# A change to a kernel

A Trainium2 kernel in raw Bass. Each change is traced through the code before it is run; then its result is given, and at the end why.

## The inputs

From the reference program:

~~~python
kernel_name = 'mk_adaln_d1_jaxref_r4_6c6e47'
_drawn_inputs = setup_inputs
def setup_inputs(seed: int=0):
    np.random.seed(seed)
    _w = jnp.asarray
    def _L0_attn_setup():
        import jax, jax.numpy as jnp
        import numpy as np
        D_MODEL = 256
        N_HEADS = 16
        HEAD_DIM = D_MODEL // N_HEADS
        NEG_INF = jnp.float32(-1e+30)
        def _alibi_causal_mask(S, dtype):
            q = jnp.arange(S)[:, None]
            k = jnp.arange(S)[None, :]
            return jnp.where(k <= q, -(q - k).astype(dtype), NEG_INF)
        key = jax.random.key(seed)
        ks = jax.random.split(key, 5)
        B, S, D = (4, 512, D_MODEL)
        scale = 1.0 / np.sqrt(D)
        x = jax.random.normal(ks[0], (B, S, D), dtype=jnp.float32)
        w_qkv = jax.random.normal(ks[1], (3 * D, D), dtype=jnp.float32) * scale
        b_qkv = jnp.zeros((3 * D,), dtype=jnp.float32)
        w_out = jax.random.normal(ks[2], (D, D), dtype=jnp.float32) * scale
        b_out = jnp.zeros((D,), dtype=jnp.float32)
        return {'x': x, 'w_qkv': w_qkv, 'b_qkv': b_qkv, 'w_out': w_out, 'b_out': b_out}
    _L0_attn_in = _L0_attn_setup()
    def _L0_ffn_setup():
        import jax, jax.numpy as jnp
        import numpy as np
        TOP_P = 0.3
        key = jax.random.key(seed)
        k1, k2, k3, k4 = jax.random.split(key, 4)
        B, S, D, H, E = (4, 1024, 256, 256, 8)
        x = jax.random.normal(k1, (B, S, D), dtype=jnp.float32)
        gate_W = jax.random.normal(k2, (E, D), dtype=jnp.float32) / np.float32(np.sqrt(D))
        expert_W = jax.random.normal(k3, (E, H, D), dtype=jnp.float32) / np.float32(np.sqrt(D))
        out_W = jax.random.normal(k4, (D, H), dtype=jnp.float32) / np.float32(np.sqrt(H))
        return {'x': x, 'gate_W': gate_W, 'expert_W': expert_W, 'out_W': out_W}
    _L0_ffn_in = _L0_ffn_setup()
    _L0_c = _w((lambda *s: np.random.randn(*s).astype(np.float32) * 0.05)(32, 256))
    _L0_wmod = _w((lambda *s: np.random.randn(*s).astype(np.float32) * 0.05)(256, 6 * 256) * 256 ** (-0.5))
    _d = {'L0_attn_x': _L0_attn_in['x'], 'L0_attn_w_qkv': _L0_attn_in['w_qkv'], 'L0_attn_b_qkv': _L0_attn_in['b_qkv'], 'L0_attn_w_out': _L0_attn_in['w_out'], 'L0_attn_b_out': _L0_attn_in['b_out'], 'L0_ffn_gate_W': _L0_ffn_in['gate_W'], 'L0_ffn_expert_W': _L0_ffn_in['expert_W'], 'L0_ffn_out_W': _L0_ffn_in['out_W'], 'L0_c': _L0_c, 'L0_wmod': _L0_wmod}
    _x0 = _d['L0_attn_x']
    _d['L0_attn_x'] = jax.random.normal(jax.random.fold_in(jax.random.key(seed), 1), (32, 512, 256), dtype=_x0.dtype)
    del _x0
    return _d
def setup_inputs(seed=0):
    import zlib
    import numpy as np
    out = dict(_drawn_inputs(seed))
    spreads = {'L0_attn_b_qkv': (0.0, 0.294), 'L0_attn_b_out': (0.0, 0.32)}
    factors = {}
    for name, (base, spread) in spreads.items():
        noise = np.random.default_rng([zlib.crc32(name.encode()), seed]).standard_normal(out[name].shape)
        drawn = base * np.exp(spread * noise) if base else spread * noise
        out[name] = jnp.asarray(drawn.astype(out[name].dtype))
    for name, factor in factors.items():
        out[name] = (out[name] * factor).astype(out[name].dtype)
    return out
~~~

## The kernel

This version passes the check below. Parts that the changes do not touch are left out, as marked.

~~~python
from contextlib import ExitStack
import numpy as np
import concourse.bass as bass
from concourse import mybir
F32 = mybir.dt.float32
F16 = mybir.dt.float16
BF16 = mybir.dt.bfloat16
ALU = mybir.AluOpType
ACT = mybir.ActivationFunctionType
AX = mybir.AxisListType
P = 128
WS = 16.0
FS = 4 * WS * WS
QONE = 64.0
EPS = 1e-5
TOP_P = 0.3
SLOTS = 16
PE_AT = {
    0: [(0, "out", 0, -2), (3, "ta", 0, 1)],
    1: [(0, "out", 1, -2), (3, "mt", 1, 0)],
    2: [(0, "ta", 1, 1), (2, "pv", 3, -1)],
    3: [],
# ... lines 23 to 35 left out
BANK = {("ta", 0): 1, ("ta", 1): 0, ("mt", 1): 1, ("qk", 0): 1, ("qk", 1): 0, ("t2", 0): 1, ("t2", 1): 0,
# ... lines 37 to 39 left out
ACT_AT = {
# ... lines 41 to 45 left out
    5: [(2, "negm", 2, 0)],
    6: [(0, "vst", 0, 1), (1, "gate_exp", 0, -2)],
    7: [(0, "ou", 0, 0), (1, "qk_hi", 2, 1), (2, "z0", 0, -2)],
    8: [(3, "negm", 3, 0)],
# ... lines 50 to 53 left out
    13: [(0, "z0", 3, -2)],
    14: [(0, "vst", 1, 1), (2, "negm", 0, 1), (3, "ou", 2, 0)],
}
DVE_AT = {
    0: [(0, "rmax", 1, 0), (0, "ot", 0, -2), (3, "bn_c", 0, -2), (3, "ot", 1, -2)],
    1: [(3, "bn_c", 1, -2)],
    2: [(1, "bn_c", 2, -2), (1, "bn_c", 3, -2), (2, "ag_c", 0, -2)],
# ... lines 61 to 63 left out
    7: [(3, "bn_a", 0, 2), (3, "bn_a", 1, 2), (3, "rmax", 3, 0)],
    8: [(0, "qk_lo", 2, 1), (0, "zs", 0, -2)],
    10: [(0, "qk_lo", 3, 1), (1, "bn_a", 2, 2), (2, "zs", 1, -2), (2, "bn_a", 3, 2)],
    11: [(0, "ag_a", 0, 2)],
    12: [(3, "zs", 2, -2)],
    13: [(1, "zs", 3, -2), (1, "rmax", 0, 1)],
}
POOL_AT = {
# ... lines 72 to 77 left out
SP_AT = {
# ... lines 79 to 87 left out
C_LOADS, M_LOADS, W_LOADS = 2, 2, 9
SILU, SILU_T, MOD, GAIN, WO_P, OW_T, WEIGHTS, ROWS = 3, 5, 9, 16, 18, 21, 31, 37
PE_SILU_T, PE_MOD, PE_TURNED, PE_MOE = 1, 2, 3, 4
HALF = 64
PARTS = 48
MX_ROWS = 49
ST_ROWS = 50
STACK_DMAS = 4
NEG = -1e30
def build(nc, x, w_qkv, b_qkv, w_out, b_out, gate_w, expert_w, out_w, cond, wmod,
          ident_d, mask_d, kaug_d, qaug_d, out):
    NB, S, D = x.shape
    H, HD = 16, 16
    QT = S // P
    DC = D // P
    E = gate_w.shape[0]
    HP = H // 2
    assert (S, D, QT, DC) == (512, 256, 4, 2) and E == 8
    ctx = ExitStack()
    with ctx:
        def sb(name, shape, dt):
            return ctx.enter_context(nc.sbuf_tensor(name, shape, dt))
        def sem(name):
            return ctx.enter_context(nc.semaphore(name))
        def dram(name, shape, dt):
            return nc.dram_tensor(name, shape, dt, kind="Internal").ap()
        ps = ctx.enter_context(nc.psum_tensor("ps", [P, 8, 512], F32))
        ST, MX, MISC = 0, 3, 6
# ... lines 116 to 126 left out
        bv = sb("bv", [P, DC], F32)
        modT = sb("modT", [P, NB, 8], F32)
        qs = sb("qs", [P, HP, S], F16)
        kz = sb("kz", [P, HP, S], F16)
        prob = sb("prob", [P, 8, 10 * P], F32)
        va = sb("va", [P, QT, H, 32], F32)
        vst = sb("vst", [P, QT, D], F32)
        mxp = sb("mxp", [P, 2, 4, 16], F32)
        mxt = sb("mxt", [P, 4, 16], F32)
# ... lines 136 to 158 left out
        gb_bc = sb("gb_bc", [P, D], F32)
        ot = sb("ot", [P, QT, D], F32)
        x1 = sb("x1", [P, QT, D], F32)
        xn_c = sb("xn_c", [P, QT, D], F32)
# ... lines 163 to 169 left out
        hl_c = sb("hl_c", [P, DC, S], F16)
        gmax = sb("gmax", [P, QT], F32)
        gsub = sb("gsub", [P, QT, E], F32)
        gexp = sb("gexp", [P, QT, E], F32)
# ... lines 174 to 180 left out
        z0 = sb("z0", [P, QT, D], F32)
        zs = sb("zs", [P, QT, D], F32)
        zg = sb("zg", [P, QT, D], F32)
        res = sb("res", [P, QT, D], F32)
# ... lines 185 to 187 left out
        def lend(rows, *dims):
            size = int(np.prod(dims))
            got = spare[0:rows, taken[0]:taken[0] + size]
            taken[0] += size
            if len(dims) == 2:
                got = got.rearrange("p (a b) -> p a b", a=dims[0])
            if len(dims) == 3:
                got = got.rearrange("p (a b c) -> p a b c", a=dims[0], b=dims[1])
            return got
# ... lines 197 to 202 left out
        bv_rep = lend(P, DC, NB)
        wo_f = vst[:, 2:4, :]
        m_nat = om[:].rearrange("p a b -> p (a b)")[:, 0:4 * P + 4 * HALF]
        ow_t = vst[:, 0:2, :]
        qk_d = dram("qk_d", [2, 2, P, 3, S], F16)
        ou_d = dram("ou_d", [4 * P, S], F32)
# ... lines 209 to 212 left out
        def sm(name):
            if name not in s:
                s[name] = sem(name)
            return s[name]
# ... lines 217 to 229 left out
        def wait(eng, name, value):
            if value > 0:
                eng.wait_ge(s[name], value)
        READ = {"ta": ("hha_ready", 2), "qk": ("qk_lo", 4), "mt": ("nm_ready", 4), "t2": ("hhc_ready", 2),
                "gate": ("gate_step", 8), "moe": ("zs_ready", 4), "v": ("v_evicted", 2), "out": ("ot_ready", 2),
                "pv": ("ou_ready", 4)}
        def live(b):
            return 0 <= b < NB
        def iterations(eng, one, first=-2):
            for i in range(first, NB + 2):
                one(i)
        early = ("load_a", "bn_a", "ag_a", "norm_a")
        def play(i, t, table, steps, part=None):
            for place in range(4):
                for at, name, n, off in table.get(t, []):
                    if at == place and live(i + off) and not (name in early and i + off == 0):
                        steps[name](i + off, n)
                if part is not None and place < 3:
                    part(i, t, place)
        SIDE = [(t, name, n, off) for t in range(SLOTS) for at, name, n, off in sorted(PE_AT.get(t, []), key=lambda x: x[0])]
        def before(name, n, b):
            at = [k for k, x in enumerate(SIDE) if x[1:3] == (name, n)][0]
            i = b - SIDE[at][3]
            for back in range(1, 3 * len(SIDE)):
                laps, k = divmod(at - back, len(SIDE))
                _, other, m, off = SIDE[k]
                if BANK[other, m] == BANK[name, n] and live(i + off + laps):
                    return other, m, i + off + laps
            return None
        def max_at(i, t):
            return (i + 1, t - 8) if t >= 8 else (i, t + 8)
        CHUNK = [[(0, 0, 1), (1, 1, 1), (2, 2, 1), (3, 3, 1)], [(0, 1, 3), (2, 3, 1)], [(1, 2, 2)]]
        PCOL = {0: 4 * P, 1: 8 * P, 2: 7 * P}
        BLOCKS = [4, 4, 2]
        MX_AT = [(0, 5), (11, 1), (7, 1)]
        MOVES = [6, 2, 2]
        ROWS_AT = [[(0, 0, 1, 0), (1, 1, 1, 1), (2, 2, 1, 2), (3, 3, 1, 3)], [(3, 0, 3, 1), (2, 1, 1, 0)],
                   [(1, 0, 1, 0), (2, 0, 1, 1)]]
        def mask_key(u):
            return mk[:, u * P:(u + 1) * P]
        EYE = mk[:, 4 * P:4 * P + 4 * HALF]
        @block.sync
        def _(sp):
            def ld(name, dst, src, **kw):
                sp.dma_start(dst, src, **kw).then_inc(s[name], 16)
# ... lines 275 to 293 left out
            def load_a(b, _):
                wait(sp, "xna_ready", b * QT)
                sp.dma_start(xa[:], x[b].rearrange("(t p) d -> p t d", p=P)).then_inc(s["xa_loaded"], 16)
            def store_qk(b, n):
                wait(sp, "qk_lo", b * 4 + n + 1)
                for g in (n // 2 * 2, n // 2 * 2 + 1):
                    wait(sp, f"stack_loaded{g}", b * STACK_DMAS * 16)
                both = 1 - n % 2
                sp.dma_start(qk_d[n % 2, n // 2, :, both:both + 2, :], qk_st[:, n % 2]).then_inc(
                    s[f"qk_stored{n}"], 16)
                sp.dma_start(qk_d[n % 2, n // 2, :, 2 * (n % 2), :], qk_st[:, n % 2, 0]).then_inc(s[f"qk_stored{n}"], 16)
            def load_stack(b, g):
                c, at = g // 2, 64 * (g % 2)
                wait(sp, f"qk_stored{2 * c}", (b + 1) * 32)
                wait(sp, f"qk_stored{2 * c + 1}", (b + 1) * 32)
                wait(sp, "st_ready", b * 48 - 48 + 12 * (g + 1))
                done = s[f"stack_loaded{g}"]
                pr = slice(2 * g, 2 * g + 2)
                src = qk_d[:, c, at:at + 64].rearrange("k (a j r) l t -> k a j (r l) t", a=2, j=2)
                for j in range(2):
                    rows = slice(HALF * j, HALF * j + PARTS)
                    sp.dma_start(qs[rows, pr, :], src[0, :, j].rearrange("a r t -> r a t")).then_inc(done, 16)
                    sp.dma_start(kz[rows, pr, :], src[1, :, j].rearrange("a r t -> r a t")).then_inc(done, 16)
            def load_aug(b, g):
                wait(sp, "nm_ready", b * 4 + g + 1)
                sp.dma_start(qs[MX_ROWS::HALF, 2 * g:2 * g + 2, :].rearrange("j a (t q) -> j (a t) q", t=QT),
                             negm[:]).then_inc(s["aug_loaded"], 16)
            def store_ou(b, g):
                wait(sp, "ou_ready", b * 4 + g + 1)
                wait(sp, "oc_loaded", b * 16)
                wait(sp, "zc_loaded", b * 16)
                sp.dma_start(ou_d[P * g:P * (g + 1), :], ou[:, g, :]).then_inc(s["ou_stored"], 16)
            def load_z(b, _):
                wait(sp, "ou_stored", (b + 1) * 64)
                wait(sp, "zr_ready", b)
                sp.dma_start(zc[:], ou_d.rearrange("(h r) (u t) -> h r u t", r=32, u=4)[:, 16]).then_inc(
                    s["zc_loaded"], 16)
            def load_o(b, _):
                wait(sp, "ou_stored", (b + 1) * 64)
                wait(sp, "om_ready", b * 2)
                src = ou_d.rearrange("(h r) t -> r h t", r=32)[0:HD]
                sp.dma_start(oc[:].rearrange("p c t -> p (c t)"), src).then_inc(s["oc_loaded"], 16)
            def store_rz(b, _):
                wait(sp, "zr_ready", b + 1)
                wait(sp, "rz_loaded", b * 16)
                sp.dma_start(rz_d.rearrange("h (u t) -> (h u) t", u=4), zr[:]).then_inc(s["rz_stored"], 16)
            def load_rz(b, _):
                wait(sp, "rz_stored", (b + 1) * 16)
                wait(sp, "om_ready", b * 2)
                src = rz_d.rearrange("(o h) t -> o h t", o=1).broadcast_to([HD, H, S])
                sp.dma_start(rz[:].rearrange("p c t -> p (c t)"), src).then_inc(s["rz_loaded"], 16)
            def load_c(b, _):
                wait(sp, "xg_ready", b)
                sp.dma_start(xc[:], x[b].rearrange("(t p) d -> p t d", p=P)).then_inc(s["xc_loaded"], 16)
            def load_ga(b, _):
                wait(sp, "ot_ready", b * 2)
                wait(sp, "rows_stored", 16)
                src = rows_d[b:b + 1, 0:2 * D].rearrange("o (k d) -> o k d", k=2).broadcast_to([P, 2, D])
                sp.dma_start(ga_bc[:], src).then_inc(s["ga_loaded"], 16)
            def load_gb(b, _):
                wait(sp, "zg_ready", b * 2)
                wait(sp, "rows_stored", 16)
                sp.dma_start(gb_bc[:], rows_d[b:b + 1, 2 * D:3 * D].broadcast_to([P, D])).then_inc(
                    s["gb_loaded"], 16)
            def store_res(b, _):
                wait(sp, "res_ready", (b + 1) * 2)
                sp.dma_start(out[b].rearrange("(t p) d -> p t d", p=P), res[:]).then_inc(s["res_stored"], 16)
# ... lines 361 to 363 left out
            def one(i):
                for t in range(SLOTS):
                    if (i, t) == (-2, 1):
                        wait(sp, "set_dve", ROWS)
                        sp.dma_start(rows_d, mrow).then_inc(s["rows_stored"], 16)
                    play(i, t, SP_AT, steps)
# ... lines 370 to 372 left out
        def _(pe):
            mm = nc.tensor.matmul
            def turn(n, src, rows=P):
                return nc.tensor.transpose(ps[:, n // 4, (n % 4) * P:(n % 4) * P + rows], src, ident[0:rows, 0:rows])
            pe.wait_ge(s["ld_c"], C_LOADS * 16)
            pe.wait_ge(s["set_dve"], SILU)
# ... lines 379 to 383 left out
            for n, part in enumerate((1, 0, 4, 3)):
                for c in range(DC):
                    for k in range(DC):
                        col = part * D + c * P
                        mm(ps[:, 6, (2 * n + c) * NB:(2 * n + c + 1) * NB], wm_nat[:, k, col:col + P],
                           c_silu_t[:, k, :], start=(k == 0), stop=(k == DC - 1))
            for n, part in enumerate((2, 5)):
                for k in range(DC):
                    x_ = mm(ps[0:NB, 7, n * D:(n + 1) * D], c_silu_t[:, k, :],
                            wm_nat[:, k, part * D:(part + 1) * D], start=(k == 0), stop=(k == DC - 1))
            x_.then_inc(s["set_pe"], 1)
# ... lines 395 to 410 left out
            def experts():
                pe.wait_ge(s["set_dve"], WEIGHTS)
                for c in range(DC):
                    for e in range(2):
                        for k in range(DC):
                            mm(ps[:, ST + c, e * D:(e + 1) * D], ex_nat[:, e, k, c * P:(c + 1) * P],
                               ow_t[:, k, :], start=(k == 0), stop=(k == DC - 1))
                for c in range(DC):
                    x_ = mm(ps[0:NB, ST + 2, 0:D], bv_rep[:, c, :], wo_f[:, c, :], start=(c == 0), stop=(c == DC - 1))
                x_.then_inc(s["set_pe"], 1)
            def products(dst, pairs):
                for n, (a, b) in enumerate(pairs):
                    x_ = mm(dst, a, b, start=(n == 0), stop=(n == len(pairs) - 1))
                return x_
            def to(name, n, b):
                prev = before(name, n, b)
                if prev is not None:
                    pname, pn, pb = prev
                    rd, per = READ[pname]
                    wait(pe, rd, pb * per + (2 if pname == "gate" else pn + 1))
                return ps[:, MISC + BANK[name, n], :]
            def ta(b, n):
                dst = to("ta", n, b)
                wait(pe, "xna_ready", (b + 1) * QT)
                for t in range(QT):
                    x_ = nc.tensor.transpose(dst[:, t * P:(t + 1) * P], xn_a[:, t, n * P:(n + 1) * P], ident[:])
                x_.then_inc(s["ta_ready"], 1)
            def t2(b, n):
                dst = to("t2", n, b)
                wait(pe, "xnc_ready", (b + 1) * QT)
                for t in range(QT):
                    x_ = nc.tensor.transpose(dst[:, t * P:(t + 1) * P], xn_c[:, t, n * P:(n + 1) * P], ident[:])
                x_.then_inc(s["t2_ready"], 1)
            def qk(b, n):
                dst = to("qk", n, b)
                wait(pe, "hla_ready", (b + 1) * 2)
                col = (n % 2) * D + (n // 2) * P
                w = slice(col, col + P)
                pairs = []
                for c in range(DC):
                    pairs += [(wqkv_hi[:, c, w], hh_a[:, c, :]), (wqkv_hi[:, c, w], hl_a[:, c, :]),
                              (wqkv_lo[:, c, w], hh_a[:, c, :])]
                products(dst, pairs).then_inc(s["qk_ready"], 1)
            def v_(b, n):
                dst = to("v", n, b)
                wait(pe, "hla_ready", (b + 1) * 2)
                for u in range(2):
                    t = slice((2 * n + u) * P, (2 * n + u + 1) * P)
                    pairs = []
                    for c in range(DC):
                        pairs += [(hh_a[:, c, t], wqkv_hi[:, c, 2 * D:]), (hh_a[:, c, t], wqkv_lo[:, c, 2 * D:]),
                                  (hl_a[:, c, t], wqkv_hi[:, c, 2 * D:])]
                    x_ = products(dst[:, u * D:(u + 1) * D], pairs)
                x_.then_inc(s["v_ready"], 1)
            def mt(b, n):
                dst = to("mt", n, b)
                wait(pe, "mxt_ready", b * 4 + n + 1)
                nc.tensor.transpose(dst[0:16, 0:P], mxt[:, n, :], ident[:]).then_inc(s["mt_ready"], 1)
            def out_(b, n):
                dst = to("out", n, b)
                wait(pe, "ol_ready", (b + 1) * 2)
                for u in range(2):
                    t = slice((2 * n + u) * P, (2 * n + u + 1) * P)
                    pairs = []
                    for c in range(DC):
                        pairs += [(oh[:, c, t], wo_hi[:, c, :]), (oh[:, c, t], wo_lo[:, c, :]),
                                  (ol[:, c, t], wo_hi[:, c, :])]
                    x_ = products(dst[:, u * D:(u + 1) * D], pairs)
                x_.then_inc(s["out_ready"], 1)
            def gate(b, _):
                dst = to("gate", 0, b)
                wait(pe, "hlc_ready", (b + 1) * 2)
                for u in range(QT):
                    t = slice(u * P, (u + 1) * P)
                    pairs = []
                    for c in range(DC):
                        pairs += [(hh_c[:, c, t], gw_hi[:, c, :]), (hh_c[:, c, t], gw_lo[:, c, :]),
                                  (hl_c[:, c, t], gw_hi[:, c, :])]
                    x_ = products(dst[:, u * E:(u + 1) * E], pairs)
                x_.then_inc(s["gate_ready"], 1)
            def moe(b, n):
                dst = to("moe", n, b)
                wait(pe, "hlc_ready", (b + 1) * 2)
                t = slice(n * P, (n + 1) * P)
                pairs = []
                for c in range(DC):
                    pairs += [(hh_c[:, c, t], moe_hi[:, c, :]), (hh_c[:, c, t], moe_lo[:, c, :]),
                              (hl_c[:, c, t], moe_hi[:, c, :])]
                products(dst, pairs).then_inc(s["moe_ready"], 1)
            def score(b, h, n, m):
                rows = slice(HALF * (h % 2), HALF * (h % 2) + ST_ROWS)
                half = slice(HALF * (h % 2), HALF * (h % 2) + HALF)
                bank = ps[:, ST + n, :]
                if n == 0 and m < 2:
                    x_ = mm(bank.rearrange("p (t k) -> p t k", t=QT)[:, :, HALF * m:HALF * m + HALF], mask_key(2 + m)[half],
# ... lines 506 to 513 left out
            def row_score(b, pos, h, n, m):
                rows = slice(HALF * (h % 2), HALF * (h % 2) + MX_ROWS)
                half = slice(HALF * (h % 2), HALF * (h % 2) + HALF)
                bank = ps[:, MX + n, :]
                if n == 0 and m < 2:
                    x_ = mm(bank.rearrange("p (t k) -> p t k", t=QT)[:, :, HALF * m:HALF * m + HALF], mask_key(m)[half],
# ... lines 520 to 559 left out
            def one(i):
                if i == 0:
                    pe.wait_ge(s["set_dve"], ROWS)
                for t in range(SLOTS):
                    if (i, t) == (-1, 1):
                        experts()
                    play(i, t, PE_AT, steps, both)
            iterations(pe, one)
        @block.scalar
        def _(act):
# ... lines 570 to 573 left out
            def exp(b, h, n):
                if n == 0 and h % 4 == 0:
                    wait(act, "pv_done", b * 4 + h // 4 - 1)
                wait(act, "st_ready", b * 48 + 3 * h + n + 1)
                at, w = [(0, 512), (512, 512), (1024, 256)][n]
                nc.scalar.activation(prob[:, h % 8, at:at + w], ps[:, ST + n, 0:w], ACT.Exp,
                                     scale=1.0 / FS).then_inc(s["exp_done"], 1)
            def turned(name, ready, mod, hf, hh, hf_sem, hh_sem, hl_sem, users):
                def full(b, n):
                    wait(act, ready, b * 2 + n + 1)
                    wait(act, hl_sem, b * 2)
                    nc.scalar.activation(hf[:, n, :], ps[:, MISC + BANK[name, n], :], ACT.Identity,
                                         bias=modT[:, b, mod + 2 + n:mod + 3 + n],
                                         scale=modT[:, b, mod + n:mod + n + 1]).then_inc(s[hf_sem], 1)
                def high(b, n):
                    wait(act, ready, b * 2 + n + 1)
                    for user, per in users:
                        wait(act, user, b * per)
                    nc.scalar.activation(hh[:, n, :], ps[:, MISC + BANK[name, n], :], ACT.Identity,
                                         bias=modT[:, b, mod + 2 + n:mod + 3 + n],
                                         scale=modT[:, b, mod + n:mod + n + 1]).then_inc(s[hh_sem], 1)
                return full, high
            def qk_hi(b, n):
                wait(act, "qk_ready", b * 4 + n + 1)
                k = n % 2
                if n >= 2:
                    wait(act, f"qk_stored{n - 2}", (b + 1) * 32)
                else:
                    wait(act, f"qk_stored{n + 2}", b * 32)
                nc.scalar.activation(qk_st[:, k, 0, :], ps[:, MISC + BANK["qk", n], :], ACT.Identity,
                                     bias=bqk[:, 2 * k + n // 2:2 * k + n // 2 + 1]).then_inc(s["qk_hi"], 1)
            def vst_(b, n):
                wait(act, "v_ready", b * 2 + n + 1)
                wait(act, "va_ready", b * 4)
                nc.scalar.activation(vst[:, 2 * n:2 * n + 2, :],
                                     ps[:, MISC + BANK["v", n], :].rearrange("p (u d) -> p u d", u=2),
                                     ACT.Copy, scale=1.0 / WS).then_inc(s["v_evicted"], 1)
            def negm_(b, n):
                wait(act, "mt_ready", b * 4 + n + 1)
                wait(act, "aug_loaded", (b * 4 + n) * 16)
                nc.scalar.activation(negm[:], ps[0:16, MISC + BANK["mt", n], 0:P], ACT.Copy,
                                     scale=-1.0 / FS).then_inc(s["nm_ready"], 1)
            def z0_(b, n):
                wait(act, "moe_ready", b * 4 + n + 1)
                wait(act, "scl_ready", b + 1)
                wait(act, "zs_ready", b * 4)
                nc.scalar.activation(z0[:, n, :], ps[:, MISC + BANK["moe", n], 0:D], ACT.Copy,
                                     scale=scl[:, 0, n:n + 1]).then_inc(s["z0_ready"], 1)
            def sums_out(b, g):
                wait(act, "pv_done", b * 4 + g + 1)
                if g == 0:
                    wait(act, "ou_stored", b * 64)
                nc.scalar.activation(ou[:, g, :], ps[:, MISC + BANK["pv", g], :], ACT.Copy).then_inc(s["ou_ready"], 1)
            def gate_exp(b, _):
                wait(act, "gate_step", b * 8 + 2)
                wait(act, "gate_step", b * 8)
                nc.scalar.activation(gexp[:], gsub[:], ACT.Exp, scale=1.0 / WS).then_inc(s["gate_exp"], 1)
            def o_hi(b, c):
                wait(act, "om_ready", b * 2 + c + 1)
                wait(act, "out_ready", b * 2)
                wait(act, "ol_ready", b * 2)
                nc.scalar.activation(oh[:, c, :], om[:, c, :], ACT.Copy).then_inc(s["oh_ready"], 1)
            def one(i):
                if i == 0:
                    act.wait_ge(s["set_dve"], ROWS)
                    act.wait_ge(s["rows_stored"], 16)
                for t in range(SLOTS):
                    if (i, t) == (-1, 1):
                        act.wait_ge(s["set_dve"], WEIGHTS)
                        act.wait_ge(s["ld_w"], W_LOADS * 16)
                    play(i, t, ACT_AT, steps, lambda i, t, n: live(i) and exp(i, t, n))
            hf_a_, hh_a_ = turned("ta", "ta_ready", 0, hf_a, hh_a, "hfa_ready", "hha_ready", "hla_ready",
                                  [("v_ready", 2), ("qk_ready", 4)])
            hf_c_, hh_c_ = turned("t2", "t2_ready", 4, hf_c, hh_c, "hfc_ready", "hhc_ready", "hlc_ready",
                                  [("moe_ready", 4), ("gate_ready", 1)])
            steps = dict(hf_a=hf_a_, hh_a=hh_a_, hf_c=hf_c_, hh_c=hh_c_, qk_hi=qk_hi, vst=vst_, negm=negm_, z0=z0_,
                         ou=sums_out, gate_exp=gate_exp, oh=o_hi)
            iterations(act, one)
        @block.vector
        def _(dve):
            v = nc.vector
            k = [0]
            def step(ins):
                k[0] += 1
                ins.then_inc(s["set_dve"], 1)
                dve.wait_ge(s["set_dve"], k[0])
            def stats(xt, st, loaded, per, name, norm):
                def one_tile(b, t):
                    wait(dve, loaded, (b + 1) * 16 if per == 16 else b * 2 + t // 2 + 1)
                    wait(dve, norm, b * QT)
                    v.bn_stats(st[:, t, :], xt[:, t, :]).then_inc(s[name], 1)
                return one_tile
            def aggregate(st, mv, ve, nm, names, norm, rs):
                s_st, s_ag, s_rdy = names
                def whole(b, _):
                    wait(dve, norm, b * QT)
                    wait(dve, s_st, (b + 1) * QT)
                    for t in range(QT):
                        v.bn_aggr(mv[:, t, :], st[:, t, :]).then_inc(s[s_ag], 1)
                    wait(dve, s_ag, (b + 1) * QT)
                    wait(dve, rs, b)
                    v.tensor_scalar(ve[:], mv[:, :, 1], EPS, None, ALU.add).then_inc(s[s_rdy], 1)
                    v.tensor_scalar(nm[:], mv[:, :, 0], -1.0, None, ALU.mult).then_inc(s[s_rdy], 1)
                return whole
            def qk_lo(b, n):
                wait(dve, "qk_hi", b * 4 + n + 1)
                kk = n % 2
                v.scalar_tensor_tensor(qk_st[:, kk, 1, :], ps[:, MISC + BANK["qk", n], :],
                                       bqk[:, 2 * kk + n // 2:2 * kk + n // 2 + 1], qk_st[:, kk, 0, :], ALU.add,
                                       ALU.subtract).then_inc(s["qk_lo"], 1)
            def ot_(b, n):
                wait(dve, "out_ready", b * 2 + n + 1)
                wait(dve, "ga_loaded", (b + 1) * 16)
                wait(dve, "x1_ready", b * 2)
                v.tensor_tensor(ot[:, 2 * n:2 * n + 2, :], ps[:, MISC + BANK["out", n], :].rearrange("p (u d) -> p u d", u=2),
                                ga_bc[:, 0:1, :].broadcast_to([P, 2, D]), ALU.mult).then_inc(s["ot_ready"], 1)
            def zs_(b, n):
                wait(dve, "z0_ready", b * 4 + n + 1)
                wait(dve, "zg_ready", b * 2)
                v.scalar_tensor_tensor(zs[:, n, :], ps[:, MISC + BANK["moe", n], D:2 * D], scl[:, 1, n:n + 1], z0[:, n, :],
                                       ALU.mult, ALU.add).then_inc(s["zs_ready"], 1)
            def did(b, m):
                wait(dve, "gate_step", b * 8 + m)
            def spread8(a):
                return a[:].rearrange("p (t o) -> p t o", o=1).broadcast_to([P, QT, E])
            def gate_max(b, _):
                lg = ps[:, MISC + BANK["gate", 0], 0:QT * E].rearrange("p (t e) -> p t e", t=QT)
                wait(dve, "gate_ready", b + 1)
                v.tensor_reduce(gmax[:], lg, AX.X, ALU.max).then_inc(s["gate_step"], 1)
                did(b, 1)
                v.tensor_tensor(gsub[:], lg, spread8(gmax), ALU.subtract).then_inc(s["gate_step"], 1)
            def gate_sum(b, _):
                wait(dve, "gate_exp", b + 1)
                v.tensor_reduce(gsum[:], gexp[:], AX.X, ALU.add).then_inc(s["gate_step"], 1)
                did(b, 3)
                v.reciprocal(grec[:], gsum[:]).then_inc(s["gate_step"], 1)
            def gate_p(b, _):
                did(b, 4)
                v.tensor_tensor(gp[:], gexp[:], spread8(grec), ALU.mult).then_inc(s["gate_step"], 1)
                did(b, 5)
                v.tensor_scalar(gtop[:], gp[:], TOP_P, None, ALU.is_gt).then_inc(s["gate_step"], 1)
            def gate_count(b, _):
                did(b, 6)
                v.tensor_reduce(gcnt[:], gtop[:], AX.X, ALU.add).then_inc(s["gate_step"], 1)
                did(b, 7)
                v.tensor_scalar(gcnt0[:], gcnt[:], -1.0 / WS, float(E) / WS, ALU.mult, ALU.add).then_inc(s["gate_step"], 1)
            def gate_scale(b, _):
                wait(dve, "zs_ready", b * 4)
                wait(dve, "z0_ready", b * 4)
                did(b, 8)
                v.tensor_tensor(scl[:, 0, :], gcnt0[:], gp[:, :, 0], ALU.mult)
                v.scalar_tensor_tensor(scl[:, 1, :], gcnt[:], 1.0 / WS, gp[:, :, 1], ALU.mult,
                                       ALU.mult).then_inc(s["scl_ready"], 1)
            def gate_rest(b, _):
                gate_sum(b, 0)
                gate_p(b, 0)
                gate_count(b, 0)
                gate_scale(b, 0)
            def maxima(b, pos, n):
                g, h = pos // 4, pos ^ 1
                at = (h % 2) * 2 + h % 4 // 2
                wait(dve, "mx_ready", b * 48 + 3 * pos + n + 1)
                bank = ps[:, MX + n, 0:BLOCKS[n] * P]
                first, apart = MX_AT[n]
                v.tensor_reduce(mxp[:, g % 2, at, first:first + apart * (BLOCKS[n] - 1) + 1:apart],
                                bank.rearrange("p (m k) -> p m k", k=P), AX.X, ALU.max).then_inc(s["mx_read"], 1)
            def rows_max(b, g):
                wait(dve, "mx_read", b * 48 + 12 * (g + 1))
                wait(dve, "mt_ready", b * 4 + g - 3)
                v.tensor_reduce(mxt[:, g, :], mxp[:, g % 2].rearrange("p h (m k) -> p (h m) k", k=4), AX.X,
                                ALU.max).then_inc(s["mxt_ready"], 1)
            def invert(b, _):
                wait(dve, "zc_loaded", (b + 1) * 16)
                wait(dve, "rz_stored", b * 16)
                v.reciprocal(zr[:], zc[:]).then_inc(s["zr_ready"], 1)
            steps = dict(
                bn_a=stats(xa, st_a, "xa_loaded", 16, "lna_stats", "xna_ready"),
                bn_c=stats(x1, st_c, "x1_ready", 2, "lnc_stats", "xnc_ready"),
                ag_a=aggregate(st_a, mv_a, ve_a, nm_a, ("lna_stats", "lna_aggr", "lna_ready"), "xna_ready", "rsa_ready"),
                ag_c=aggregate(st_c, mv_c, ve_c, nm_c, ("lnc_stats", "lnc_aggr", "lnc_ready"), "xnc_ready", "rsc_ready"),
                qk_lo=qk_lo, ot=ot_, zs=zs_, gate_max=gate_max, gate_rest=gate_rest, gate_sum=gate_sum, gate_p=gate_p,
                gate_count=gate_count, gate_scale=gate_scale, invert=invert, rmax=rows_max)
            dve.wait_ge(s["ld_c"], C_LOADS * 16)
            dve.wait_ge(s["set_act"], 1)
            step(v.tensor_scalar(c_exp, c_exp, 1.0, None, ALU.add))
            step(v.reciprocal(c_exp, c_exp))
            step(v.tensor_tensor(c_silu, c_exp, c_nat, ALU.mult))
            assert k[0] == SILU
            dve.wait_ge(s["set_pe"], PE_SILU_T)
            flat = ps[:].rearrange("p a b -> p (a b)")
            for c in range(DC):
                step(v.tensor_copy(c_silu_t[:, c, :], flat[:, (22 + c) * P:(22 + c) * P + NB]))
            assert k[0] == SILU_T
            for t in range(QT):
                steps["bn_a"](0, t)
            steps["ag_a"](0, 0)
            dve.wait_ge(s["set_pe"], PE_MOD)
            dve.wait_ge(s["ld_m"], M_LOADS * 16)
            for n in range(4):
                src = ps[:, 6, 2 * n * NB:2 * (n + 1) * NB].rearrange("p (c b) -> p c b", c=2)
                step(v.tensor_scalar(modT[:, :, 2 * n:2 * n + 2].rearrange("p b c -> p c b"), src,
                                     1.0 if n % 2 == 0 else 0.0, None, ALU.add))
            assert k[0] == MOD
            g = ps[0:NB, 7, :]
            step(v.tensor_scalar(g_sgn, g, 0.0, 2.0, ALU.is_ge, ALU.mult))
            step(v.tensor_scalar(g_sgn, g_sgn, -1.0, None, ALU.add))
            step(v.tensor_tensor(g_abs, g, g_sgn, ALU.mult))
            step(v.tensor_scalar(g_abs, g_abs, 0.25, None, ALU.max))
            step(v.tensor_tensor(g_abs, g_abs, g_sgn, ALU.mult))
            step(v.tensor_scalar(mrow[:, 0:D], g_abs[:, 0:D], 1.0 / WS, None, ALU.mult))
            step(v.tensor_copy(mrow[:, 2 * D:3 * D], g_abs[:, D:2 * D]))
            assert k[0] == GAIN
            dve.wait_ge(s["ld_w"], W_LOADS * 16)
            for u in range(DC):
                step(v.tensor_copy(wo_p[:, u, :].rearrange("p (c r a) -> p c r a", c=DC, r=HD),
                                   wo_nat[:, u, :].rearrange("p (a c r) -> p c r a", c=DC, r=HD)))
            assert k[0] == WO_P
            def split(hi, lo, src):
                step(v.tensor_scalar(hi, src, WS, None, ALU.mult))
                step(v.scalar_tensor_tensor(lo, src, WS, hi, ALU.mult, ALU.subtract))
            dve.wait_ge(s["set_pe"], PE_TURNED)
            dve.wait_ge(s["ld_w"], W_LOADS * 16)
            step(v.tensor_copy(ow_t.rearrange("p c n -> p (c n)"), flat[:, 16 * P:20 * P]))
            step(v.tensor_copy(wo_f.rearrange("p c n -> p (c n)"), flat[:, 12 * P:16 * P]))
            step(v.tensor_copy(bv_rep, bv[:].rearrange("p (c o) -> p c o", o=1).broadcast_to([P, DC, NB])))
            assert k[0] == OW_T
            split(wqkv_hi[:].rearrange("p c n -> p (c n)"), wqkv_lo[:].rearrange("p c n -> p (c n)"),
                  flat[:, 0:12 * P])
            split(wo_hi[:].rearrange("p c n -> p (c n)"), wo_lo[:].rearrange("p c n -> p (c n)"),
                  flat[:, 12 * P:16 * P])
            for c in range(DC):
                split(gw_hi[:, c, :], gw_lo[:, c, :], flat[:, (20 + c) * P:(20 + c) * P + E])
            step(v.tensor_scalar(bqk[:], b_raw, WS, None, ALU.mult))
            step(v.tensor_copy(mk[:], m_nat))
            assert k[0] == WEIGHTS
            dve.wait_ge(s["set_ready"], 2)
            def split_experts():
                dve.wait_ge(s["set_pe"], PE_MOE)
                for c in range(DC):
                    split(moe_hi[:, c, :], moe_lo[:, c, :], ps[:, ST + c, :])
                step(v.tensor_tensor(bo_bc, ps[0:NB, ST + 2, 0:D], bo_bc, ALU.add))
                step(v.tensor_tensor(mrow[:, D:2 * D], g_abs[:, 0:D], bo_bc, ALU.mult))
                assert k[0] == ROWS
            def one(i):
                for t in range(SLOTS):
                    if (i, t) == (-1, 7):
                        split_experts()
                    bm, pos = max_at(i, t)
                    play(i, t, DVE_AT, steps, lambda i, t, n: live(bm) and maxima(bm, pos, n))
            iterations(dve, one)
        @block.gpsimd
        def _(pool):
            q = nc.gpsimd
            def norm(b, xt, xn, ve, nm, rs, ready, rs_sem, xn_sem, turned_sem):
                wait(pool, ready, (b + 1) * 2)
                q.tensor_tensor(rs[:], ve[:], neg_half[:], ALU.pow).then_inc(s[rs_sem], 1)
                wait(pool, rs_sem, b + 1)
                wait(pool, turned_sem, b * 2)
                for t in range(QT):
                    q.tensor_scalar(xn[:, t, :], xt[:, t, :], nm[:, t:t + 1], rs[:, t:t + 1], ALU.add,
                                    ALU.mult).then_inc(s[xn_sem], 1)
            def lo_part(hf_sem, hh_sem, hl_sem, hf, hh, hl, users):
                def low(b, n):
                    wait(pool, hh_sem, b * 2 + n + 1)
                    for name, per in users:
                        wait(pool, name, b * per)
                    q.tensor_tensor(hl[:, n, :], hf[:, n, :], hh[:, n, :], ALU.subtract).then_inc(s[hl_sem], 1)
                return low
            def spread(b, g):
                wait(pool, "v_evicted", (b + 1) * 2)
                wait(pool, "pv_done", b * 4 - (3 - g))
                q.tensor_scalar(va[:, :, 4 * g:4 * g + 4, 0:HD],
                                vst[:, :, 64 * g:64 * g + 64].rearrange("p t (h d) -> p t h d", h=4),
                                1.0, 0.0, ALU.mult, ALU.add).then_inc(s["va_ready"], 1)
            def normalise(b, c):
                wait(pool, "oc_loaded", (b + 1) * 16)
                wait(pool, "rz_loaded", (b + 1) * 16)
                wait(pool, "oh_ready", b * 2)
                wait(pool, "ol_ready", b * 2)
                q.tensor_tensor(om[:, c, :], oc[:, c, :], rz[:, c, :], ALU.mult).then_inc(s["om_ready"], 1)
            def o_lo(b, c):
                wait(pool, "oh_ready", b * 2 + c + 1)
                wait(pool, "out_ready", b * 2)
                q.tensor_tensor(ol[:, c, :], om[:, c, :], oh[:, c, :], ALU.subtract).then_inc(s["ol_ready"], 1)
            def add_bias(b, _):
                wait(pool, "xc_loaded", (b + 1) * 16)
                wait(pool, "ga_loaded", (b + 1) * 16)
                wait(pool, "x1_ready", b * 2)
                q.tensor_tensor(xg[:], xc[:], ga_bc[:, 1:2, :].broadcast_to([P, QT, D]), ALU.add).then_inc(s["xg_ready"], 1)
            def residual(b, n):
                wait(pool, "ot_ready", b * 2 + n + 1)
                wait(pool, "xg_ready", b + 1)
                wait(pool, "lnc_stats", b * QT)
                wait(pool, "xnc_ready", b * QT)
                wait(pool, "res_ready", b * 2)
                q.tensor_tensor(x1[:, 2 * n:2 * n + 2, :], ot[:, 2 * n:2 * n + 2, :], xg[:, 2 * n:2 * n + 2, :],
                                ALU.add).then_inc(s["x1_ready"], 1)
            def finish(b, n):
                wait(pool, "zs_ready", b * 4 + 2 * n + 2)
                wait(pool, "gb_loaded", (b + 1) * 16)
                wait(pool, "res_ready", b * 2)
                t = slice(2 * n, 2 * n + 2)
                q.tensor_tensor(zg[:, t, :], zs[:, t, :], gb_bc[:].rearrange("p (o d) -> p o d", o=1).broadcast_to([P, 2, D]),
                                ALU.mult).then_inc(s["zg_ready"], 1)
                wait(pool, "zg_ready", b * 2 + n + 1)
                wait(pool, "res_stored", b * 16)
                q.tensor_tensor(res[:, t, :], zg[:, t, :], x1[:, t, :], ALU.add).then_inc(s["res_ready"], 1)
            def one(i):
                for t in range(SLOTS):
                    play(i, t, POOL_AT, steps)
            steps = dict(
                norm_a=lambda b, _: norm(b, xa, xn_a, ve_a, nm_a, rs_a, "lna_ready", "rsa_ready", "xna_ready", "ta_ready"),
                norm_c=lambda b, _: norm(b, x1, xn_c, ve_c, nm_c, rs_c, "lnc_ready", "rsc_ready", "xnc_ready", "t2_ready"),
                hl_a=lo_part("hfa_ready", "hha_ready", "hla_ready", hf_a, hh_a, hl_a, [("v_ready", 2), ("qk_ready", 4)]),
                hl_c=lo_part("hfc_ready", "hhc_ready", "hlc_ready", hf_c, hh_c, hl_c, [("moe_ready", 4), ("gate_ready", 1)]),
                spread=spread, om=normalise, ol=o_lo, xg=add_bias, x1=residual, finish=finish)
            q.memset(neg_half[:], -0.5).then_inc(s["set_ready"], 1)
            pool.wait_ge(s["set_ready"], 1)
            steps["norm_a"](0, 0)
            q.memset(va[:], 1.0)
            q.memset(mxp[:], -3e38).then_inc(s["set_ready"], 1)
            pool.wait_ge(s["set_ready"], 2)
            iterations(pool, one)
_INS = ["L0_attn_x", "L0_attn_w_qkv", "L0_attn_b_qkv", "L0_attn_w_out", "L0_attn_b_out", "L0_ffn_gate_W",
        "L0_ffn_expert_W", "L0_ffn_out_W", "L0_c", "L0_wmod"]
def constants():
    at = np.arange(P)
    row = at % HALF
    keys = [np.where(at[None, :] < row[:, None] + HALF * u, NEG, 0.0) for u in range(2)]
    queries = [np.where(at[None, :] > row[:, None] + HALF * u, NEG, 0.0) for u in range(2)]
    eye = np.tile(np.where(row[:, None] == np.arange(HALF)[None, :], 1.0, 0.0), (1, 4))
    mask = np.concatenate([*keys, *queries, eye], axis=1).astype(np.float32)
    kaug = np.full((2, 8, 512), FS, np.float16)
    kaug[0] = np.arange(512) * (FS / QONE)
    qaug = np.full((1, 8, 512), QONE, np.float16)
    return {"ident": np.eye(P, dtype=np.float32), "mask": mask, "kaug": kaug, "qaug": qaug}
def kernel(**inputs):
    import concourse.bacc as bacc
    from concourse.bass_utils import run_bass_kernel_spmd
    nc = bacc.Bacc("TRN2", target_bir_lowering=False, num_devices=1)
    arrays = {name: np.ascontiguousarray(inputs[name]) for name in _INS}
    arrays.update(constants())
    args = [nc.dram_tensor(f"in_{name}", a.shape, mybir.dt.from_np(a.dtype), kind="ExternalInput").ap()
            for name, a in arrays.items()]
    shape = arrays["L0_attn_x"].shape
    out = nc.dram_tensor("out_0", shape, F32, kind="ExternalOutput").ap()
    build(nc, *args, out)
    r = run_bass_kernel_spmd(nc, [{f"in_{name}": a for name, a in arrays.items()}], core_ids=[0])
    return r.results[0]["out_0"]
~~~

## The check

Each version is built for the chip and then run in the instruction-level simulator with its race detector on. The run must end, and the outputs must be finite and agree with the reference within bounds. A version can fail by a data race, a semaphore race, a deadlock, NaN or inf, wrong values, a read of memory that it has not written, or a refusal by the build. The simulator fills memory that was never written with NaN and refuses most reads of bytes that still belong to an earlier tile.

## Change 1, to the kernel above

~~~diff
--- before.py
+++ after.py
@@ -811,6 +811,7 @@
                 dve.wait_ge(s["set_pe"], PE_MOE)
                 for c in range(DC):
                     split(moe_hi[:, c, :], moe_lo[:, c, :], ps[:, ST + c, :])
+                v.scalar_tensor_tensor(ot[:].rearrange("p a b -> p (a b)")[:,0:512], ps[:,ST,:], 0.0, vst[:].rearrange("p a b -> p (a b)")[:,0:512], ALU.add, ALU.max, accum_out=gmax[:,0:1])
                 step(v.tensor_tensor(bo_bc, ps[0:NB, ST + 2, 0:D], bo_bc, ALU.add))
                 step(v.tensor_tensor(mrow[:, D:2 * D], g_abs[:, 0:D], bo_bc, ALU.mult))
                 assert k[0] == ROWS
~~~

### Trace

1. There is one hunk, inside `split_experts()` on the vector queue, after the two `split` pairs. It adds one `scalar_tensor_tensor` with these operands:
   - output: `ot` flat columns 0:512, i.e. `ot[:, 0:2, :]`;
   - inputs: `ps[:,ST,:]` (bank 0, 512 fp32) and `vst` flat columns 0:512, i.e. `vst[:, 0:2, :]`;
   - scalar 0.0, ops add then max, and `accum_out=gmax[:,0:1]`.

   It has no `then_inc` and no new wait. `step` is not called, so `k[0]` and the `ROWS` assert are unchanged.

2. Are the shapes and operands legal? `ot` and `vst` are [128, 4, 256] F32, so each flattens to 1024 columns and 0:512 fits. Bank 0 is 512 fp32. One tensor input is in PSUM and one in SBUF, within the Trainium skill's PSUM rule of at most one PSUM tensor input for a VectorE instruction. All operands start at partition 0. The accumulator goes to a [P,1] slice of `gmax` [P,4]. Nothing here is visibly illegal.

3. Is bank 0 fully written and stable? `experts()` writes `ps[:, ST + c, e * D:(e + 1) * D]` for e=0,1, so bank 0 gets columns 0..511. Its last matmul increments `set_pe` to 4, and DVE waits `PE_MOE` = 4. The next writer of bank 0 is `score` at i=0 (body partly left out), behind `pe.wait_ge(s["set_dve"], ROWS)`. The value 37 comes from a DVE step issued after the added instruction, whose own increment fires on completion on a strict FIFO engine. ACT's `exp` is gated by `live(i)`, so it does not run at i=-1. Bank 0 closes.

4. Can the write of `ot` or `gmax` meet another access? The first real `ot_` is for b=0 on the same queue, long afterwards and after further `step` waits. Pool reads `ot` only after `ot_ready` reaches 1. `gmax` is written and read only on DVE, by `gate_max`, much later. Both leftovers are overwritten before use, so no values change.

5. Is `vst[:, 0:2, :]` written before this read? Yes: `ow_t = vst[:, 0:2, :]`, and `step(v.tensor_copy(ow_t..., flat[:, 16 * P:20 * P]))` fills all 512 columns on DVE, followed by a wait. There is no NaN source.

6. Who writes `vst[:, 0:2, :]` next? ACT does, in `vst_(b, 0)`: `vst[:, 2 * n:2 * n + 2, :]` with n=0. `ACT_AT[6]` holds `(0, "vst", 0, 1)`. At i=-2, b=-1 is not live. At i=-1, b=0 is live, so the write sits at ACT (-1, slot 6). The added read sits at DVE (-1, slot 7), before that slot's `play`.

7. Does ACT wait for the read? Its waits are `v_ready` >= 1 and `va_ready` >= 0, the latter skipped. Earlier on ACT at (-1,1) stands `set_dve` >= WEIGHTS = 31. The added read comes after count 35 (31 plus four steps of the two splits), so 31 is met well before it. ACT's wait for ROWS is only at i == 0.

8. Does `v_ready` carry an order from the read through PE? `v_(0,0)` waits `hla_ready` >= 2 (Pool, from `hf_a` and `hh_a` of batch 0) plus the bank predecessor in `to`. The PE slot and BANK entry of `v` are left out. A predecessor of batch 0 could be `qk`, giving at most a `qk_lo` count. `qk_lo` 2 and 3 are at DVE slots 8 and 10, and 0 and 1 must be in the omitted earlier slots. The earlier ones precede `split_experts()` and imply nothing about the added read. PE order puts `experts()` at (-1,1) before `v_`, which protected the old PE reader of `ow_t`. It does not protect a new DVE reader that itself waits for the end of `experts()`.

9. Could `v_(0,0)` depend on `qk_lo` 3 or 4, which follow the read? `qk_hi` 2 is at ACT slot 7, after the `vst` write at ACT slot 6. A PE `v_` needing `qk_lo` 3 would need ACT slot 7 before ACT slot 6, a cycle the passing kernel cannot hold. That route is ruled out. `set_dve` 37 is awaited by PE only at i=0, and on SP at (-2,1) `rows_stored` gates nothing that ACT's slot 6 awaits.

10. The other direction: does DVE wait for the write of `vst`? Its only new wait is `set_pe` 4, from PE before `v_`. Its earlier `qk_lo` waits see `qk_hi` counts 1 and 2, which ACT issues before slot 6, as slots 5 and 6 hold no `qk_hi`. The consumer of `v_evicted` is Pool's `spread`, and no printed DVE wait before this point depends on `va_ready`. So nothing orders the pair either way.

11. Weighing: the ACT write of `vst[:, 0:2, :]` for batch 0 and the added DVE read of the same bytes share no semaphore path. The stale value would be harmless, since `ot` and `gmax` are rewritten, but the race detector judges accesses. The other operands close. The forecast is a data race on `vst`; the remaining doubt is the omitted table rows.

Verdict before the run: it fails with a data race (chance of passing: 8 in 100).

### Result

The version failed with a data race.

~~~text
RaceCondition: Single-core race (core 0)
READ(vst) without proper synchronization with prior op WRITE(vst) which is Activation instruction #8, but this READ is only synchronized with Activation instructions through #7.
Prior Instruction I-26045 : ACT Activation wait:S[v_ready]>=1 out=[dt.float32@vst_set:[[1024, 128], [1, 512]]] in=[dt.float32@ps_set+3584:[[4096, 128], [1, 512]], 0, 0.0625, 0] func=ActivationFunctionType.Copy  update:S[v_evicted]++1
Current Instruction I-32315 : DVE TensorScalarPtr wait:S[set_dve]>=35 out=[dt.float32@ot_set:[[1024, 128], [1, 512]], dt.float32@gmax_set:[[4, 128], [1, 1]]] in=[dt.float32@ps_set:[[4096, 128], [1, 512]], 0, dt.float32@vst_set:[[1024, 128], [1, 512]]] op0=AluOpType.add reverse0=False op1=AluOpType.max reverse1=False apply_transpose=False is_tensor_scalar_addr=False is_scalar_tensor_tensor=True is_tensor_tensor_scan=False negate_second_output=False 
~~~

## Trying a fix

Steps 6, 7 and 11 found it: I-26045, `vst_(0, 0)` on ACT, waits only for `v_ready` >= 1, while I-32315, the added `vst` read on DVE, follows `set_dve` 35. ACT's last `set_dve` wait, WEIGHTS = 31, does not cover that read; ROWS = 37 does.

~~~diff
--- before.py
+++ after.py
@@ -606,4 +606,6 @@
                 wait(act, "v_ready", b * 2 + n + 1)
                 wait(act, "va_ready", b * 4)
+                if b == 0 and n == 0:
+                    wait(act, "set_dve", ROWS)
                 nc.scalar.activation(vst[:, 2 * n:2 * n + 2, :],
                                      ps[:, MISC + BANK["v", n], :].rearrange("p (u d) -> p u d", u=2),
~~~

`set_dve` reaches 37 only through steps behind the added read, so ACT overwrites `vst` after it. The new risk is a cycle: ACT slot 6 of i=-1 now awaits `split_experts()` at DVE slot 7. That needs `set_pe` 4 from PE slot 1 and likely `qk_hi` counts 1 and 2, which ACT issues before slot 6 because `qk_hi` 2 stands at slot 7. The left-out rows keep a small doubt. Chance of passing: 91 in 100.

The patched version passed the check.

The run confirms that `vst_(0, 0)` can wait for `ROWS` without a deadlock, as the forecast argued with a likely guess at left-out rows; the patched version was not run on a chip. It cures the fault and keeps the whole change. Count 36 already follows the read, so 37 orders one more step than needed. ACT gives up running slot 6 onward of i=-1 beside `split_experts()`.

## Why change 1 failed

The deciding rule, from the message, is that a read and a write of the same bytes on two engines need a semaphore path.

In the passing kernel the last reader of `ow_t` was PE in `experts()`, ahead of `v_` on PE's queue, and `v_ready` carried that order to ACT.

On a chip the two accesses could overlap, but only `ot` and `gmax` receive the result, and `ot_` and `gate_max` overwrite both before use. By the code, the final output would be unharmed; not run.

The trace in hindsight. Steps 6 to 8 decided it, and step 10 closed the other direction. One sentence of step 10 is false: Pool's `spread` is not the only consumer of `v_evicted`. `READ` maps `"v"` to `("v_evicted", 2)`, so PE also waits for it in `to` before the next use of that bank, and a DVE wait on a later PE result could have carried the write to DVE. The step did not examine that route; the message shows that none of DVE's waits before the read carried it.

Steps 8 and 10 leaned on left-out table rows, for the place and bank of `v` and the early `qk_hi` entries. The message puts `v` 0 in bank 7, and DVE's knowledge of ACT stops at instruction #7, one before the write. That the patched version runs to the end shows that nothing DVE needs before count 37 waits for ACT's slot 6 or later. Step 11's remark that the stale value is harmless agrees with the code.

To carry over. When an added instruction reads a buffer that first holds setup data and is later reused, find the next writer on another engine and check that its waits cover the new reader, directly or through other engines. A path that protected the old reader on PE need not protect one on DVE.
